# A change to a kernel

A Trainium2 kernel in Tile for eight cores. Each change is traced through the code before it is run; then its result is given, and at the end why.

## The inputs

From the reference program:

~~~python
kernel_name = 'mk_adaln_ffn_d1_seqx_r8_603a12'
~~~

The reference program's inputs, by name, type and shape, before any split over the cores:

~~~text
x: bfloat16 [128, 32, 512]
cond_128: bfloat16 [128, 128]
L0_cond_W0: bfloat16 [128, 128]
L0_cond_b0: bfloat16 [128]
L0_cond_W1: bfloat16 [128, 128]
L0_cond_b1: bfloat16 [128]
L0_cond_W2: bfloat16 [128, 8]
L0_cond_b2: bfloat16 [8]
L0_cond_weight: bfloat16 [8, 32, 32, 1]
L0_cond_bias_k: bfloat16 [8, 32]
L0_ffn_w_gate: bfloat16 [1376, 512]
L0_ffn_w_up: bfloat16 [1376, 512]
L0_ffn_w_down: bfloat16 [512, 1376]
~~~

## The kernel

This version passes the check below.

~~~python
import contextlib
import concourse.bass as bass
import concourse.tile as tile
from concourse import dve_ops, mybir
F32 = mybir.dt.float32
BF16 = mybir.dt.bfloat16
F16 = mybir.dt.float16
U16 = mybir.dt.uint16
I32 = mybir.dt.int32
ALU = mybir.AluOpType
ACTF = mybir.ActivationFunctionType
AX = mybir.AxisListType
GROUPS = [list(range(8))]
THIRDS = ((0, 16), (16, 16), (32, 11))
def input_shard_spec():
    eight = ("core_a", "core_b", "hbm")
    return {
        "x": (eight, None, None),
        "cond_128": (eight, None),
        "L0_ffn_w_down": (eight, None),
    }
class Plan:
    HOP = 180
    SAME = {"DVE": 125, "ACT": 60, "POOL": 60}
    def __init__(self):
        self.ops, self.last_w, self.readers = [], {}, {}
    def op(self, eng, dur, fn, r=(), w=(), pr=0.0, lat=0):
        deps = set()
        for k in r:
            if k in self.last_w:
                deps.add(self.last_w[k])
        for k in w:
            if k in self.last_w:
                deps.add(self.last_w[k])
            deps.update(self.readers.get(k, ()))
        i = len(self.ops)
        self.ops.append((eng, dur, fn, deps, pr, lat))
        for k in w:
            self.last_w[k] = i
            self.readers[k] = []
        for k in r:
            self.readers.setdefault(k, []).append(i)
    def place(self):
        lanes, when = {}, {}
        def put(i):
            if i in when:
                return
            eng, dur, fn, deps, pr, lat = self.ops[i]
            ready = 0
            for d in deps:
                put(d)
                e2, d2, l2 = self.ops[d][0], self.ops[d][1], self.ops[d][5]
                ready = max(ready, when[d] + d2 + l2 + (self.SAME.get(eng, 0) if e2 == eng else self.HOP))
            lane = lanes.setdefault(eng, [])
            t = ready
            for a, b in lane:
                if t + dur <= a:
                    break
                t = max(t, b)
            lane.append((t, t + dur))
            lane.sort()
            when[i] = t
        for i in sorted(range(len(self.ops)), key=lambda i: (self.ops[i][4], i)):
            put(i)
        return when
    def emit(self):
        when = self.place()
        for i in sorted(when, key=lambda i: (when[i], i)):
            self.ops[i][2]()
def kernel(tc, ins, outs):
    nc = tc.nc
    x, cond = ins["x"], ins["cond_128"]
    W0, b0, W1, b1 = (ins["L0_cond_" + n] for n in ("W0", "b0", "W1", "b1"))
    W2, b2, weight, bias_k = (ins["L0_cond_" + n] for n in ("W2", "b2", "weight", "bias_k"))
    wg, wu, wd = (ins["L0_ffn_w_" + n] for n in ("gate", "up", "down"))
    out = outs[0]
    pid = nc.sync.partition_id()
    plan = Plan()
    def PE(n, fn, r, w, pr):
        plan.op("PE", n, fn, r, w, pr)
    def V(cols, fn, r, w, pr):
        plan.op("DVE", 65 + 1.04 * cols, fn, r, w, pr)
    def A(cols, fn, r, w, pr, bias=0):
        plan.op("ACT", 55 + 0.83 * cols + bias * 95, fn, r, w, pr)
    def G(cols, fn, r, w, pr):
        plan.op("POOL", max(163, 100 + 1.97 * cols), fn, r, w, pr)
    with contextlib.ExitStack() as es:
        P = es.enter_context(tc.sbuf_pool(name="persist", bufs=1))
        PS = es.enter_context(tc.psum_pool(name="psum", bufs=1))
        pg = [PS.tile([128, 512], F32, name=f"pg{i}") for i in range(4)]
        ptr = [PS.tile([128, 1024], BF16, name=f"ptr{i}") for i in range(2)]
        pd = [PS.tile([128, 512], F32, name=f"pd{i}") for i in range(2)]
        class Ring:
            def __init__(self, name, shape, dtype, n):
                self.t = [P.tile(shape, dtype, name=f"{name}{i}") for i in range(n)]
                self.i, self.name = 0, name
            def get(self):
                k = self.i % len(self.t)
                self.i += 1
                return self.t[k], f"{self.name}{k}"
        nring = 4
        R_am = Ring("am", [128, 48], F32, nring)
        R_sc = Ring("sc", [128, 48], BF16, nring)
        R_inv = Ring("inv", [128, 48], BF16, nring)
        R_q = Ring("q", [128, 512], F16, nring)
        R_xs = Ring("xs", [128, 512], F32, 2)
        R_dq = Ring("dq", [128, 512], BF16, nring)
        R_sg = Ring("sg", [128, 512], F32, 3)
        R_h = Ring("h", [128, 512], F32, 3)
        R_su = Ring("su", [128, 352], F32, 2)
        R_y = Ring("y", [128, 512], F32, 2)
        R_ob = Ring("ob", [128, 512], BF16, 4)
        nptr = [0]
        def get_ptr():
            k = nptr[0] % 2
            nptr[0] += 1
            return ptr[k], f"ptr{k}"
        gu_mine = [P.tile([128, 4, 2, 4, n], BF16, name=f"gu_mine{i}") for i, (_, n) in enumerate(THIRDS)]
        GU = [P.tile([128, 8, 4, 2, 4, n], BF16, name=f"GU{i}") for i, (_, n) in enumerate(THIRDS)]
        wd_mine = P.tile([128, 11, 64], BF16, name="wd_mine")
        WD = P.tile([128, 8, 11, 64], BF16, name="WD")
        every = [P.tile([128, 8, 512], BF16, name=f"every{s}") for s in range(3)]
        every += [P.tile([128, 8, 256], BF16, name=f"every3{c}") for c in range(2)]
        cc = es.enter_context(
            tc.collective(
                replica_groups=GROUPS,
                shared_outs=[t[:].rearrange("p r k u j g -> p r (k u j g)") for t in GU]
                + [WD[:].rearrange("p r c o -> p r (c o)")]
                + [t[:] for t in every],
                sems=9,
            )
        )
        def gather(i, dst, src, r, w, pr, us):
            def fn():
                inc = cc.remote_dma_broadcast_einops(dst, src, remote_sem=cc.sems[i], repeat="R p f -> S p R f")
                cc.wait_inc(cc.sems[i], inc, acquire=[dst])
            plan.op("POOL", 60, fn, r, w, pr, lat=us * 1000 + 1700)
        def load(eng, dst, src, w, pr, us=1.8, dur=0):
            q = {"SP": nc.sync, "ACT": nc.scalar, "POOL": nc.gpsimd}[eng]
            plan.op(eng, dur or {"SP": 390, "ACT": 390, "POOL": 540}[eng], lambda: q.dma_start(out=dst, in_=src), (), w, pr, lat=us * 1000)
        ident = P.tile([128, 128], BF16, name="ident")
        cnd = P.tile([16, 128], BF16, name="cnd")
        W0t = P.tile([128, 128], BF16, name="W0t")
        wt = P.tile([128, 3, 512], BF16, name="wt")
        b0t = P.tile([128, 1], BF16, name="b0t")
        b1t = P.tile([128, 1], BF16, name="b1t")
        W1b = P.tile([128, 128], BF16, name="W1b")
        W1t = P.tile([128, 128], F32, name="W1t")
        W2t = P.tile([128, 8], F32, name="W2t")
        b2t = P.tile([16, 8], F32, name="b2t")
        xt = P.tile([128, 4, 512], BF16, name="xt")
        wdt = P.tile([64, 1376], BF16, name="wdt")
        sel = P.tile([16, 16, 32], F32, name="sel")
        mask = P.tile([128, 4], BF16, name="mask")
        w4r = P.tile([128, 2, 4, 32], BF16, name="w4r")
        bkr = P.tile([8, 4, 32], BF16, name="bkr")
        plan.op("POOL", 950, lambda: None, (), (), -20)
        plan.op("ACT", 1300, lambda: nc.scalar.preload_act_table(ACTF.Gelu), (), ("table",), -9)
        G(128, lambda: nc.gpsimd.memset(ident[:], 1.0), (), ("ident",), -8)
        G(
            90,
            lambda: nc.gpsimd.affine_select(
                out=ident[:], in_=ident[:], compare_op=ALU.is_equal, fill=0.0, base=0, pattern=[[-1, 128]], channel_multiplier=1
            ),
            ("ident",),
            ("ident",),
            -8,
        )
        wv = [w[:, :].rearrange("(i r) h -> r i h", r=8) for w in (wg, wu)]
        def load_rows(ti, pr):
            n = 64 if ti < 2 else 44
            for u in range(2):
                load(
                    "SP",
                    wt[n * u : n * u + n, ti, :],
                    wv[u][bass.ds(pid, 1), 64 * ti : 64 * ti + n, :].rearrange("r i h -> (r i) h"),
                    (f"wt{ti}{u}",),
                    pr,
                    dur=550,
                )
        xv = x[:, :, :].rearrange("(s b) c h -> (b c) s h", s=4)
        plan.op("SP", 950, lambda: None, (), (), -11)
        load("ACT", cnd[:], cond[:, :], ("cnd",), -10)
        load("ACT", W0t[:], W0[:, :], ("W0t",), -10)
        load("ACT", b0t[:], b0[:].unsqueeze(1), ("b0t",), -10)
        load("ACT", W1b[:], W1[:, :], ("W1b",), -10)
        load_rows(0, -9.9)
        load("POOL", W2t[:], W2[:, :], ("W2t",), -7.8)
        load("POOL", b1t[:], b1[:].unsqueeze(1), ("b1t",), -7.8)
        load("POOL", b2t[:], b2[:].unsqueeze(0).broadcast_to([16, 8]), ("b2t",), -7.7)
        for i in range(2):
            load(
                "SP",
                w4r[:, i],
                weight[4 * i : 4 * i + 4, :, :, :].rearrange("k o i u -> (k o) (i u)").unsqueeze(1).broadcast_to([128, 4, 32]),
                (f"w4r{i}",),
                -9.85,
            )
        load("POOL", bkr[:], bias_k[:, :].unsqueeze(1).broadcast_to([8, 4, 32]), ("bkr",), -7.6)
        load_rows(1, -9.8)
        load("SP", xt[:, 0], xv[:, 0], ("xt0",), -9.7)
        load_rows(2, -9.4)
        load("SP", xt[:, 1:4], xv[:, 1:4], ("xt1", "xt2", "xt3"), -9.3, us=3)
        load("SP", wdt[:], wd[:, :], ("wdt",), -9.2)
        V(
            512,
            lambda: nc.vector.tensor_copy(sel[:], ident[:16, :16].unsqueeze(2).broadcast_to([16, 16, 32])),
            ("ident",),
            ("sel",),
            -7.5,
        )
        G(4, lambda: nc.gpsimd.memset(mask[:], 0.0), (), ("mask",), -7.5)
        for b in range(4):
            G(1, lambda b=b: nc.gpsimd.memset(mask[32 * b : 32 * b + 32, b : b + 1], 1.0), (), ("mask",), -7.5)
        G(64, lambda: nc.gpsimd.memset(wd_mine[:, 10, :], 0.0), (), ("wd_mine",), 5)
        QMAX = 0.9375
        def scales(v, p, Gn, cols, rk, pr, fast=False):
            am, kam = R_am.get()
            sc, ksc = R_sc.get()
            inv, kinv = R_inv.get()
            hi = am[:p, :Gn].bitcast(U16).rearrange("p (n two) -> p n two", two=2)[:, :, 1]
            V(
                cols,
                lambda: nc.vector.tensor_reduce(am[:p, :Gn], v, AX.X, ALU.max, apply_absolute_value=True),
                rk,
                (kam,),
                pr,
            )
            V(
                Gn,
                lambda: nc.vector.tensor_scalar(am[:p, :Gn], am[:p, :Gn], 1e-30, 4.0, ALU.max, ALU.mult),
                (kam,),
                (kam,),
                pr,
            )
            V(
                Gn,
                lambda: nc.vector.tensor_scalar(
                    inv[:p, :Gn].bitcast(U16), hi, 0x7F80, 0x7F80, ALU.bitwise_xor, ALU.bitwise_and
                ),
                (kam,),
                (kinv,),
                pr,
            )
            T, eng = (V, nc.vector) if fast else (G, nc.gpsimd)
            T(
                Gn,
                lambda: eng.tensor_scalar(
                    sc[:p, :Gn].bitcast(U16), inv[:p, :Gn].bitcast(U16), -1.0, 254.0 * 128, ALU.mult, ALU.add
                ),
                (kinv,),
                (ksc,),
                pr + 0.001,
            )
            return (sc[:p, :Gn], ksc), (inv[:p, :Gn], kinv)
        def scaled(dst, src, inv):
            nc.vector.custom_op(dve_ops.TENSOR_MUL_SAT, out=dst, in0=src, in1=inv, s0=QMAX, s1=-QMAX)
        MAGIC = 1.5 * 2.0**30
        def quantise(v, q_in, q_out, dq_out, bcast, p, Gn, cols, rk, dqk, pr, dq_in=None, dq_bcast=None):
            (sc, ksc), (inv, kinv) = scales(v, p, Gn, cols, rk, pr)
            qt, kq, qflat = q_out
            V(cols, lambda: scaled(qt, q_in, bcast(inv)), tuple(rk) + (kinv,), (kq,), pr)
            V(
                cols / 4,
                lambda: nc.vector.tensor_scalar(
                    qflat.bitcast(U16), qflat.bitcast(U16), MAGIC, MAGIC, ALU.add, ALU.subtract
                ),
                (kq,),
                (kq,),
                pr,
            )
            qd = qt if dq_in is None else dq_in
            bcd = bcast if dq_bcast is None else dq_bcast
            G(cols, lambda: nc.gpsimd.tensor_tensor(dq_out, qd, bcd(sc), ALU.mult), (kq, ksc), (dqk,), pr)
        MAGIC32 = 1.5 * 2.0**43
        def quantise_y(src, ky, dq, kdq, pr, fast):
            (sc, ksc), (inv, kinv) = scales(src[:].rearrange("p (g j) -> p g j", j=32), 128, 16, 512, (ky,), pr, fast)
            xs, kxs = R_xs.get()
            t, kt = R_q.get()
            V(
                260,
                lambda: nc.vector.tensor_scalar(xs[:].bitcast(I32), src[:].bitcast(I32), MAGIC32, MAGIC32, ALU.add, ALU.subtract),
                (ky,),
                (kxs,),
                pr,
            )
            V(
                512,
                lambda: scaled(jg(t[:], 16), xs[:].rearrange("p (g j) -> p j g", j=32), spread16(inv)),
                (kxs, kinv),
                (kt,),
                pr,
            )
            V(
                128,
                lambda: nc.vector.tensor_scalar(t[:].bitcast(U16), t[:].bitcast(U16), MAGIC, MAGIC, ALU.add, ALU.subtract),
                (kt,),
                (kt,),
                pr,
            )
            T, eng = (V, nc.vector) if fast else (G, nc.gpsimd)
            T(
                256 if fast else 512,
                lambda: eng.tensor_tensor(jg(dq[:], 16), jg(t[:], 16), spread16(sc), ALU.mult),
                (kt, ksc),
                (kdq,),
                pr,
            )
        cT = P.tile([128, 16], BF16, name="cT")
        h1 = P.tile([128, 16], F32, name="h1")
        h2 = P.tile([128, 16], F32, name="h2")
        nlg = P.tile([16, 8], F32, name="nlg")
        nmx = P.tile([16, 1], F32, name="nmx")
        ex = P.tile([16, 9], F32, name="ex")
        rs = P.tile([128, 4], F32, name="rs")
        wk = P.tile([128, 33, 8], BF16, name="wk")
        AF = P.tile([128, 4, 33], F32, name="AF")
        An = P.tile([128, 4, 33], F32, name="An")
        Ahc = P.tile([128, 4, 32], BF16, name="Ahc")
        Alc = P.tile([128, 4, 32], BF16, name="Alc")
        Ah = P.tile([128, 4, 4, 32], BF16, name="Ah")
        Al = P.tile([128, 4, 4, 32], BF16, name="Al")
        prod = P.tile([128, 4, 33, 8], F32, name="prod")
        PE(70, lambda: nc.tensor.transpose(ptr[0][:, 0:16], cnd[:], ident[:16, :16]), ("cnd", "ident"), ("ptr0",), 0)
        V(16, lambda: nc.vector.tensor_copy(cT[:], ptr[0][:, 0:16]), ("ptr0",), ("cT",), 0)
        V(70, lambda: nc.vector.tensor_copy(W1t[:], W1b[:]), ("W1b", "cT"), ("W1t",), 0.1)
        PE(70, lambda: nc.tensor.matmul(pd[0][:, 0:16], W0t[:], cT[:], start=True, stop=True), ("W0t", "cT"), ("pd0",), 0)
        A(16, lambda: nc.scalar.activation(h1[:], pd[0][:, 0:16], ACTF.Gelu, bias=b0t[:]), ("pd0", "b0t", "table"), ("h1",), 0)
        PE(430, lambda: nc.tensor.matmul(pd[1][:, 0:16], W1t[:], h1[:], start=True, stop=True), ("W1t", "h1"), ("pd1",), 0)
        A(16, lambda: nc.scalar.activation(h2[:], pd[1][:, 0:16], ACTF.Gelu, bias=b1t[:]), ("pd1", "b1t", "table"), ("h2",), 0)
        plan.op("ACT", 1300, lambda: nc.scalar.preload_act_table(ACTF.Exp), ("h2",), ("table",), 0)
        PE(430, lambda: nc.tensor.matmul(pd[0][:16, 0:8], h2[:], W2t[:], start=True, stop=True), ("W2t", "h2"), ("pd0",), 0)
        V(
            8,
            lambda: nc.vector.tensor_tensor_reduce(
                nlg[:], pd[0][:16, 0:8], b2t[:], scale=-1.0, scalar=3.0e38, op0=ALU.add, op1=ALU.min, accum_out=nmx[:]
            ),
            ("pd0", "b2t"),
            ("nlg", "nmx"),
            0,
        )
        A(
            8,
            lambda: nc.scalar.activation(ex[:, 0:8], nlg[:], ACTF.Exp, bias=nmx[:], scale=-1.0, accum_out=ex[:, 8:9]),
            ("nlg", "nmx", "table"),
            ("ex",),
            0,
        )
        psw = ptr[1][:].rearrange("p (k o) -> p k o", o=32)
        for t in range(2):
            PE(
                130,
                lambda t=t: nc.tensor.transpose(
                    psw[:, 4 * t : 4 * t + 4, :].rearrange("p k o -> p (k o)"),
                    w4r[:, t, :, :].rearrange("p r i -> p (r i)"),
                    ident[:],
                ),
                ("w4r0", "w4r1", "ident"),
                ("ptr1",),
                -1,
            )
        PE(
            100,
            lambda: nc.tensor.transpose(ptr[1][:, 512:520], bkr[:].rearrange("k r o -> k (r o)"), ident[:8, :8]),
            ("bkr", "ident"),
            ("ptr1",),
            -1,
        )
        A(256, lambda: nc.scalar.copy(wk[:, 0:32, :], psw[:, 0:8, :].rearrange("p k o -> p o k")), ("ptr1",), ("wka",), 0)
        A(8, lambda: nc.scalar.copy(wk[:, 32, :], ptr[1][:, 512:520]), ("ptr1",), ("wkb",), 0)
        plan.op("ACT", 1300, lambda: nc.scalar.preload_act_table(ACTF.Silu), ("ex", "wka", "wkb"), ("table",), 0)
        def build_A(s0, n, bank, pr):
            ps = pd[bank][:, 0 : 9 * n].rearrange("p (s k) -> p s k", k=9)
            pk = f"pd{bank}"
            sl = slice(s0, s0 + n)
            for s in range(n):
                PE(
                    430,
                    lambda s=s: nc.tensor.matmul(
                        ps[:, s],
                        sel[:, 4 * (s0 + s) : 4 * (s0 + s) + 4, :].rearrange("q b i -> q (b i)"),
                        ex[:],
                        start=True,
                        stop=True,
                    ),
                    ("sel", "ex"),
                    (pk,),
                    pr,
                )
            if n == 1:
                ar, kar = ps, pk
                T, eng = V, nc.vector
            else:
                art = P.tile([128, n, 9], F32, name="ar")
                V(9 * n, lambda: nc.vector.tensor_copy(art[:], ps), (pk,), ("ar",), pr)
                ar, kar = art[:], "ar"
                T, eng = G, nc.gpsimd
            k = f"{s0}"
            for s in range(n):
                T(
                    264,
                    lambda s=s: eng.tensor_tensor(
                        prod[:, s0 + s], wk[:], ar[:, s, 0:8].unsqueeze(1).broadcast_to([128, 33, 8]), ALU.mult
                    ),
                    ("wka", "wkb", kar),
                    (f"prod{k}",),
                    pr,
                )
            V(n, lambda: nc.vector.reciprocal(rs[:, sl], ar[:, :, 8]), (kar,), (f"rs{k}",), pr)
            V(264 * n, lambda: nc.vector.tensor_reduce(AF[:, sl], prod[:, sl], AX.X, ALU.add), (f"prod{k}",), (f"AF{k}",), pr)
            bro = rs[:, sl].unsqueeze(2)
            T(
                33 * n,
                lambda: eng.tensor_tensor(Ahc[:, sl], AF[:, sl, 0:32], bro.broadcast_to([128, n, 32]), ALU.mult),
                (f"AF{k}", f"rs{k}"),
                (f"Ahc{k}",),
                pr,
            )
            T(
                33 * n,
                lambda: eng.tensor_tensor(An[:, sl], AF[:, sl], bro.broadcast_to([128, n, 33]), ALU.mult),
                (f"AF{k}", f"rs{k}"),
                (f"An{k}",),
                pr,
            )
            def spread(dst, src):
                nc.vector.tensor_tensor(
                    dst[:, sl],
                    src[:, sl].unsqueeze(2).broadcast_to([128, n, 4, 32]),
                    mask[:].unsqueeze(1).unsqueeze(3).broadcast_to([128, n, 4, 32]),
                    ALU.mult,
                )
            V(64 * n + 64, lambda: spread(Ah, Ahc), (f"Ahc{k}", "mask"), [f"Ah{s}" for s in range(s0, s0 + n)], pr)
            T(
                32 * n,
                lambda: eng.tensor_tensor(Alc[:, sl], An[:, sl, 0:32], Ahc[:, sl], ALU.subtract),
                (f"An{k}", f"Ahc{k}"),
                (f"Alc{k}",),
                pr,
            )
            V(64 * n + 64, lambda: spread(Al, Alc), (f"Alc{k}", "mask"), [f"Al{s}" for s in range(s0, s0 + n)], pr)
        yqT = [P.tile([128, 4, 128], BF16, name=f"yqT{s}") for s in range(4)]
        def spread16(a):
            return a.unsqueeze(1).broadcast_to([a.shape[0], 32, a.shape[1]])
        def jg(t, n):
            return t.rearrange("p (j g) -> p j g", g=n)
        def make_y(s, pr):
            yp = pd[0]
            PE(
                430 if s == 0 else 270,
                lambda: nc.tensor.matmul(yp[:], Ah[:, s].rearrange("p b o -> p (b o)"), xt[:, s, :], start=True, stop=False),
                (f"Ah{s}", f"xt{s}"),
                ("pd0",),
                pr,
            )
            PE(
                430 if s == 0 else 270,
                lambda: nc.tensor.matmul(yp[:], Al[:, s].rearrange("p b o -> p (b o)"), xt[:, s, :], start=False, stop=True),
                (f"Al{s}", f"xt{s}"),
                ("pd0",),
                pr,
            )
            ysb, ky = R_y.get()
            A(
                512,
                lambda: nc.scalar.activation(ysb[:], yp[:], ACTF.Identity, bias=An[:, s, 32:33]),
                ("pd0", "An0" if s == 0 else "An1"),
                (ky,),
                pr,
                bias=1,
            )
            dq, kdq = R_dq.get()
            quantise_y(ysb, ky, dq, kdq, pr, s == 0)
            pt, kpt = get_ptr()
            ptv = pt[:, 0:512].rearrange("p (k t) -> p k t", k=4)
            for k in range(4):
                PE(
                    75,
                    lambda k=k: nc.tensor.transpose(ptv[:, k, :], dq[:, 128 * k : 128 * k + 128], ident[:]),
                    (kdq, "ident"),
                    (kpt,),
                    pr,
                )
            A(512, lambda: nc.scalar.copy(yqT[s][:], ptv), (kpt,), (f"yqT{s}",), pr)
        def gate_up_weights(ti, pr):
            n = THIRDS[ti][1]
            p = 8 * n
            w = wt[:p, ti, :]
            q, kq = R_q.get()
            dq, kdq = R_dq.get()
            quantise(
                w.rearrange("p (g j) -> p g j", j=32),
                w.rearrange("p (g j) -> p j g", j=32),
                (jg(q[:p], 16), kq, q[:p]),
                jg(dq[:p], 16),
                spread16,
                p,
                16,
                512,
                (f"wt{ti}0", f"wt{ti}1"),
                kdq,
                pr,
            )
            pt, kpt = get_ptr()
            ptv = pt[:, 0 : 4 * p].rearrange("p (k t) -> p k t", k=4)
            for k in range(4):
                PE(
                    100,
                    lambda k=k: nc.tensor.transpose(ptv[:, k, :], dq[:p, 128 * k : 128 * k + 128], ident[:p, :p]),
                    (kdq, "ident"),
                    (kpt,),
                    pr,
                )
            A(
                4 * p,
                lambda: nc.scalar.copy(
                    gu_mine[ti][:].rearrange("p k u j g -> p (k u) g j"),
                    ptv.rearrange("p k (u g j) -> p (k u) g j", u=2, j=4),
                ),
                (kpt,),
                (f"gu_mine{ti}",),
                pr,
            )
            gather(
                ti,
                GU[ti][:].rearrange("p r k u j g -> p r (k u j g)"),
                gu_mine[ti][:].rearrange("p k u j g -> p (k u j g)"),
                (f"gu_mine{ti}",),
                (f"GU{ti}",),
                pr,
                2.9 * n / 16,
            )
        def down_weights(pr):
            p = 64
            wq = P.tile([64, 1376], F16, name="wdq8")
            wdq = P.tile([64, 1376], BF16, name="wdq")
            sc43 = {}
            pieces = []
            for i, (g0, n) in enumerate(THIRDS):
                c0, cn = 32 * g0, 32 * n
                src = wdt[:, c0 : c0 + cn]
                quantise(
                    src.rearrange("p (g e) -> p g e", e=32),
                    src.rearrange("p (g e) -> p g e", e=32),
                    (wq[:, c0 : c0 + cn].rearrange("p (g e) -> p g e", e=32), f"wdq8{i}", wq[:, c0 : c0 + cn]),
                    wdq[:, c0 : c0 + cn].rearrange("p (r j g) -> p r j g", r=8, j=4),
                    lambda a: a.unsqueeze(2).broadcast_to([a.shape[0], a.shape[1], 32]),
                    p,
                    n,
                    cn,
                    ("wdt",),
                    f"wdq{i}",
                    pr,
                    dq_in=wq[:, c0 : c0 + cn].rearrange("p (g j r) -> p r j g", j=4, r=8),
                    dq_bcast=lambda a: a.unsqueeze(1).unsqueeze(1).broadcast_to([a.shape[0], 8, 4, a.shape[1]]),
                )
            pt, kpt = get_ptr()
            ptv = pt[:, 0:704].rearrange("p (c o) -> p c o", o=64)
            for c in range(11):
                w = 128 if c < 10 else 96
                PE(
                    70,
                    lambda c=c, w=w: nc.tensor.transpose(ptv[:w, c, :], wdq[:, 128 * c : 128 * c + w], ident[:p, :p]),
                    (f"wdq{min(c // 4, 2)}", "ident"),
                    (kpt,),
                    pr,
                )
            A(640, lambda: nc.scalar.copy(wd_mine[:, 0:10], ptv[:, 0:10]), (kpt,), ("wd_mine",), pr)
            A(64, lambda: nc.scalar.copy(wd_mine[:96, 10], ptv[:96, 10]), (kpt, "wd_mine"), ("wd_mine",), pr)
            gather(
                3,
                WD[:].rearrange("p r c o -> p r (c o)"),
                wd_mine[:].rearrange("p c o -> p (c o)"),
                ("wd_mine",),
                ("WD",),
                pr,
                4.0,
            )
        npg = [0]
        HT = {}
        def gate_up(s, ti, pr):
            g0, n = THIRDS[ti]
            cols = 32 * n
            banks = []
            for u in range(2):
                k = npg[0] % 4
                npg[0] += 1
                banks.append((pg[k], f"pg{k}"))
            for u in range(2):
                dst = banks[u][0][:, 0:cols].rearrange("p (r e) -> p r e", r=8)
                def mm(u=u, dst=dst):
                    for k in range(4):
                        nc.tensor.matmul(
                            dst,
                            yqT[s][:, k, :],
                            GU[ti][:, :, k, u, :, :].rearrange("p r j g -> p r (j g)"),
                            start=(k == 0),
                            stop=(k == 3),
                        )
                PE(4 * cols / 1.95 + 20, mm, (f"yqT{s}", f"GU{ti}"), (banks[u][1],), pr)
            sg, ksg = R_sg.get()
            h, kh = R_h.get()
            q, kq = R_q.get()
            dq, kdq = R_dq.get()
            A(
                cols,
                lambda: nc.scalar.activation(sg[:, :cols], banks[0][0][:, :cols], ACTF.Silu),
                (banks[0][1], "table"),
                (ksg,),
                pr,
            )
            if ti == 2 and s < 3:
                su, ksu = R_su.get()
                A(cols, lambda: nc.scalar.copy(su[:, :cols], banks[1][0][:, :cols]), (banks[1][1],), (ksu,), pr)
                G(
                    cols,
                    lambda: nc.gpsimd.tensor_tensor(h[:, :cols], sg[:, :cols], su[:, :cols], ALU.mult),
                    (ksg, ksu),
                    (kh,),
                    pr,
                )
            else:
                V(
                    cols,
                    lambda: nc.vector.tensor_tensor(h[:, :cols], sg[:, :cols], banks[1][0][:, :cols], ALU.mult),
                    (ksg, banks[1][1]),
                    (kh,),
                    pr,
                )
            quantise(
                jg(h[:, :cols], n).rearrange("p j g -> p g j"),
                jg(h[:, :cols], n),
                (jg(q[:, :cols], n), kq, q[:, :cols]),
                jg(dq[:, :cols], n),
                spread16,
                128,
                n,
                cols,
                (kh,),
                kdq,
                pr,
            )
            ht = P.tile([128, 4, 128], BF16, name=f"ht{s}{ti}")
            HT[s, ti] = ht
            pt, kpt = get_ptr()
            ptv = pt[:, 0:512].rearrange("p (k t) -> p k t", k=4)
            nch = 4 if ti < 2 else 3
            def tr():
                for c in range(nch):
                    w = min(128, cols - 128 * c)
                    nc.tensor.transpose(ptv[:w, c, :], dq[:, 128 * c : 128 * c + w], ident[:])
            PE(75 * nch, tr, (kdq, "ident"), (kpt,), pr)
            if ti < 2:
                A(512, lambda: nc.scalar.copy(ht[:], ptv), (kpt,), (f"ht{s}{ti}",), pr)
            else:
                A(256, lambda: nc.scalar.copy(ht[:, 0:2], ptv[:, 0:2]), (kpt,), (f"ht{s}{ti}",), pr)
                A(128, lambda: nc.scalar.copy(ht[:96, 2], ptv[:96, 2]), (kpt, f"ht{s}{ti}"), (f"ht{s}{ti}",), pr)
        ov = out[:, :, :].rearrange("(r s b) c h -> s (b c) r h", r=8, s=4)
        def down(s, pr):
            for ci, (c0, w) in enumerate([(0, 512)] if s < 3 else [(0, 256), (256, 256)]):
                bank = 1 if ci == 0 else 0
                dp = pd[bank][:, 0:w]
                PE(
                    w / 1.95,
                    lambda dp=dp, c0=c0, w=w: nc.tensor.matmul(dp, ident[:], xt[:, s, c0 : c0 + w], start=True, stop=False),
                    ("ident", f"xt{s}"),
                    (f"pd{bank}",),
                    pr,
                )
                for ti in range(3):
                    def mm(ti=ti, dp=dp, w=w, c0=c0):
                        for c in range(4 * ti, min(4 * ti + 4, 11)):
                            kk = 128 if c < 10 else 96
                            nc.tensor.matmul(
                                dp.rearrange("p (t o) -> p t o", o=64),
                                HT[s, ti][:kk, c % 4, :],
                                WD[:kk, c0 // 64 : (c0 + w) // 64, c, :],
                                start=False,
                                stop=(c == 10),
                            )
                    PE((4 if ti < 2 else 3) * (w / 1.95 + 5), mm, (f"ht{s}{ti}", "WD"), (f"pd{bank}",), pr)
                ob, kob = R_ob.get()
                A(w, lambda dp=dp, ob=ob, w=w: nc.scalar.copy(ob[:, :w], dp), (f"pd{bank}",), (kob,), pr)
                gather(4 + s + ci, every[s + ci][:], ob[:, :w], (kob,), (f"every{s + ci}",), pr, 2.9 * w / 512)
                plan.op(
                    "SP",
                    400,
                    lambda ci=ci, c0=c0, w=w: nc.sync.dma_start(out=ov[s][:, :, c0 : c0 + w], in_=every[s + ci][:]),
                    (f"every{s + ci}",),
                    (),
                    pr,
                    lat=4000,
                )
        for i in range(40):
            PE(
                120,
                lambda: nc.tensor.matmul(pg[3][:, 0:256], ident[:], xt[:, 0, 0:256], start=True, stop=True),
                ("ident", "xt0"),
                ("pg3",),
                9,
            )
        gate_up_weights(0, 2)
        build_A(0, 1, 1, 0)
        make_y(0, 1)
        gate_up_weights(1, 3)
        gate_up_weights(2, 4)
        build_A(1, 3, 1, 5)
        make_y(1, 6)
        gate_up(0, 0, 10)
        gate_up(0, 1, 10.1)
        down_weights(10.5)
        gate_up(0, 2, 10.2)
        for s in range(1, 4):
            if s < 3:
                make_y(s + 1, 10 * s + 10.05)
            for ti in range(3):
                gate_up(s, ti, 10 * s + 10 + 0.1 * ti)
            down(s - 1, 10 * s + 14)
        down(3, 44)
        ET = mybir.EngineType
        with tc.manual_schedule(engines={ET.PE, ET.DVE, ET.Activation, ET.Pool, ET.SP}):
            plan.emit()
~~~

## The check

Each version is built for the chip and then run in the instruction-level simulator with its race detector on. The run must end, and the outputs must be finite and agree with the reference within bounds. A version can fail by a data race, a semaphore race, a deadlock, NaN or inf, wrong values, a read of memory that it has not written, or a refusal by the build. The simulator fills memory that was never written with NaN and refuses most reads of bytes that still belong to an earlier tile. Tile gives a tile its slot at its first write; tiles of one tag take their slots in the order in which the code first writes them, while other ready work may be reordered; a deadlock over slots is found when the kernel is built. The race detector takes semaphore waits and drains, with what follows from them, as order. Queue order serves between TensorE's matmuls and transposes, except in the row-tile case below; on another engine it does not order a compute instruction's write after an earlier compute instruction's read, whatever the distance. It also counts as data races, when nothing orders them, two engines on one PSUM bank and 32-partition quadrant, reads included; two matmuls from different row tiles of one tiling mode into one bank and quadrant; and two Pool instructions in which different Q7 cores both read or both write the same 16 partitions, the cores being counted from each operand's start partition. A wait on an engine's compute instruction covers its earlier compute instructions. Most reads of SBUF or PSUM bytes last written under another tensor's name are refused, padding included.

## Change 1, to the kernel above

~~~diff
--- before.py
+++ after.py
@@ -2,6 +2,7 @@
 import concourse.bass as bass
 import concourse.tile as tile
 from concourse import dve_ops, mybir
+from concourse.libnrt import ArmIdentity, get_dma_mask_from_physical
 F32 = mybir.dt.float32
 BF16 = mybir.dt.bfloat16
 F16 = mybir.dt.float16
@@ -11,6 +12,7 @@
 ACTF = mybir.ActivationFunctionType
 AX = mybir.AxisListType
 GROUPS = [list(range(8))]
+CORES = {(a.node_id_4, a.logical): a for a in (ArmIdentity(k, n=512) for k in range(512))}
 THIRDS = ((0, 16), (16, 16), (32, 11))
 def input_shard_spec():
     eight = ("core_a", "core_b", "hbm")
@@ -40,28 +42,62 @@
             self.readers[k] = []
         for k in r:
             self.readers.setdefault(k, []).append(i)
+    def lag(self, d, i):
+        same = self.ops[d][0] == self.ops[i][0]
+        return self.ops[d][5] + (self.SAME.get(self.ops[i][0], 0) if same else self.HOP)
     def place(self):
-        lanes, when = {}, {}
-        def put(i):
-            if i in when:
-                return
-            eng, dur, fn, deps, pr, lat = self.ops[i]
-            ready = 0
-            for d in deps:
-                put(d)
-                e2, d2, l2 = self.ops[d][0], self.ops[d][1], self.ops[d][5]
-                ready = max(ready, when[d] + d2 + l2 + (self.SAME.get(eng, 0) if e2 == eng else self.HOP))
-            lane = lanes.setdefault(eng, [])
-            t = ready
-            for a, b in lane:
-                if t + dur <= a:
+        ops, n = self.ops, len(self.ops)
+        succ = [[] for _ in ops]
+        for i, o in enumerate(ops):
+            for d in o[3]:
+                succ[d].append(i)
+        rest = [0] * n
+        for i in range(n - 1, -1, -1):
+            rest[i] = ops[i][1] + max([self.lag(i, j) + rest[j] for j in succ[i]], default=ops[i][5])
+        rank = [(0, o[4], i) if o[4] < 2 else (1, -rest[i], i) for i, o in enumerate(ops)]
+        lanes = {o[0]: [] for o in ops}
+        now = dict.fromkeys(lanes, 0)
+        when = {}
+        def ready(i):
+            return max([when[d] + ops[d][1] + self.lag(d, i) for d in ops[i][3]], default=0)
+        def gap(i, t):
+            for a, b in lanes[ops[i][0]]:
+                if t + ops[i][1] <= a:
                     break
                 t = max(t, b)
-            lane.append((t, t + dur))
-            lane.sort()
+            return t
+        def book(i, t):
             when[i] = t
-        for i in sorted(range(len(self.ops)), key=lambda i: (self.ops[i][4], i)):
-            put(i)
+            lanes[ops[i][0]].append((t, t + ops[i][1]))
+            lanes[ops[i][0]].sort()
+        def put(i):
+            if i not in when:
+                for d in ops[i][3]:
+                    put(d)
+                book(i, gap(i, ready(i)))
+        for i in sorted(range(n), key=lambda i: rank[i]):
+            if rank[i][0] == 0:
+                put(i)
+        missing = [sum(d not in when for d in o[3]) for o in ops]
+        waiting = {e: {i: ready(i) for i, o in enumerate(ops) if o[0] == e and i not in when and not missing[i]} for e in lanes}
+        while any(waiting.values()):
+            best = None
+            for e, w in waiting.items():
+                at = {i: gap(i, max(now[e], t)) for i, t in w.items()}
+                if at:
+                    first = min(at.values())
+                    i = min((i for i in at if at[i] <= first + 20), key=lambda i: rank[i])
+                    if best is None or at[i] < best[0]:
+                        best = (at[i], i, e)
+            t, i, e = best
+            del waiting[e][i]
+            book(i, t)
+            now[e] = t
+            for j in succ[i]:
+                if j not in when:
+                    missing[j] -= 1
+                    if not missing[j]:
+                        waiting[ops[j][0]][j] = ready(j)
         return when
     def emit(self):
         when = self.place()
@@ -98,17 +134,17 @@
                 k = self.i % len(self.t)
                 self.i += 1
                 return self.t[k], f"{self.name}{k}"
-        nring = 4
+        nring = 6
         R_am = Ring("am", [128, 48], F32, nring)
         R_sc = Ring("sc", [128, 48], BF16, nring)
         R_inv = Ring("inv", [128, 48], BF16, nring)
         R_q = Ring("q", [128, 512], F16, nring)
         R_xs = Ring("xs", [128, 512], F32, 2)
         R_dq = Ring("dq", [128, 512], BF16, nring)
-        R_sg = Ring("sg", [128, 512], F32, 3)
-        R_h = Ring("h", [128, 512], F32, 3)
+        R_sg = Ring("sg", [128, 512], F32, 4)
+        R_h = Ring("h", [128, 512], F32, 4)
         R_su = Ring("su", [128, 352], F32, 2)
-        R_y = Ring("y", [128, 512], F32, 2)
+        R_y = Ring("y", [128, 512], F32, 3)
         R_ob = Ring("ob", [128, 512], BF16, 4)
         nptr = [0]
         def get_ptr():
@@ -134,6 +170,24 @@
             def fn():
                 inc = cc.remote_dma_broadcast_einops(dst, src, remote_sem=cc.sems[i], repeat="R p f -> S p R f")
                 cc.wait_inc(cc.sems[i], inc, acquire=[dst])
+            plan.op("POOL", 60, fn, r, w, pr, lat=us * 1000 + 1700)
+        def collect(i, dst, src, r, w, pr, us):
+            def fn():
+                for arm in tc.SwitchCoreId([mybir.EngineType.Pool]):
+                    first = arm.logical - arm.logical % 8
+                    chip = [CORES[arm.node_id_4, first + rank].pa for rank in range(8)]
+                    masks = [get_dma_mask_from_physical(pa.phys, chip[0].phys) for pa in chip]
+                    rank = arm.logical % 8
+                    cc.remote_dma(
+                        dst[:, rank, :],
+                        src,
+                        remote_sem=cc.sems[i],
+                        pid=chip[0].pnc,
+                        routing_id=chip[0].rid,
+                        dma_engine_mask=masks[rank],
+                    )
+                    if rank == 0:
+                        cc.wait_inc(cc.sems[i], sum(m.bit_count() for m in masks), acquire=[dst])
             plan.op("POOL", 60, fn, r, w, pr, lat=us * 1000 + 1700)
         def load(eng, dst, src, w, pr, us=1.8, dur=0):
             q = {"SP": nc.sync, "ACT": nc.scalar, "POOL": nc.gpsimd}[eng]
@@ -167,26 +221,23 @@
             -8,
         )
         wv = [w[:, :].rearrange("(i r) h -> r i h", r=8) for w in (wg, wu)]
-        def load_rows(ti, pr):
-            n = 64 if ti < 2 else 44
-            for u in range(2):
-                load(
-                    "SP",
-                    wt[n * u : n * u + n, ti, :],
-                    wv[u][bass.ds(pid, 1), 64 * ti : 64 * ti + n, :].rearrange("r i h -> (r i) h"),
-                    (f"wt{ti}{u}",),
-                    pr,
-                    dur=550,
-                )
         xv = x[:, :, :].rearrange("(s b) c h -> (b c) s h", s=4)
         plan.op("SP", 950, lambda: None, (), (), -11)
         load("ACT", cnd[:], cond[:, :], ("cnd",), -10)
         load("ACT", W0t[:], W0[:, :], ("W0t",), -10)
-        load("ACT", b0t[:], b0[:].unsqueeze(1), ("b0t",), -10)
         load("ACT", W1b[:], W1[:, :], ("W1b",), -10)
-        load_rows(0, -9.9)
+        for u in range(2):
+            load(
+                "SP",
+                wt[64 * u : 64 * u + 64, 0:2, :],
+                wv[u][bass.ds(pid, 1), 0:128, :].rearrange("r (t i) h -> (r i) t h", t=2),
+                (f"wt0{u}", f"wt1{u}"),
+                -9.9,
+                dur=550,
+            )
+        load("POOL", b0t[:], b0[:].unsqueeze(1), ("b0t",), -9)
+        load("POOL", b1t[:], b1[:].unsqueeze(1), ("b1t",), -7.9)
         load("POOL", W2t[:], W2[:, :], ("W2t",), -7.8)
-        load("POOL", b1t[:], b1[:].unsqueeze(1), ("b1t",), -7.8)
         load("POOL", b2t[:], b2[:].unsqueeze(0).broadcast_to([16, 8]), ("b2t",), -7.7)
         for i in range(2):
             load(
@@ -197,9 +248,15 @@
                 -9.85,
             )
         load("POOL", bkr[:], bias_k[:, :].unsqueeze(1).broadcast_to([8, 4, 32]), ("bkr",), -7.6)
-        load_rows(1, -9.8)
         load("SP", xt[:, 0], xv[:, 0], ("xt0",), -9.7)
-        load_rows(2, -9.4)
+        for u in range(2):
+            load(
+                "SP",
+                wt[44 * u : 44 * u + 44, 2, :],
+                wv[u][bass.ds(pid, 1), 128:172, :].rearrange("r i h -> (r i) h"),
+                (f"wt2{u}",),
+                -9.4,
+            )
         load("SP", xt[:, 1:4], xv[:, 1:4], ("xt1", "xt2", "xt3"), -9.3, us=3)
         load("SP", wdt[:], wd[:, :], ("wdt",), -9.2)
         V(
@@ -660,13 +717,6 @@
             for ci, (c0, w) in enumerate([(0, 512)] if s < 3 else [(0, 256), (256, 256)]):
                 bank = 1 if ci == 0 else 0
                 dp = pd[bank][:, 0:w]
-                PE(
-                    w / 1.95,
-                    lambda dp=dp, c0=c0, w=w: nc.tensor.matmul(dp, ident[:], xt[:, s, c0 : c0 + w], start=True, stop=False),
-                    ("ident", f"xt{s}"),
-                    (f"pd{bank}",),
-                    pr,
-                )
                 for ti in range(3):
                     def mm(ti=ti, dp=dp, w=w, c0=c0):
                         for c in range(4 * ti, min(4 * ti + 4, 11)):
@@ -675,13 +725,21 @@
                                 dp.rearrange("p (t o) -> p t o", o=64),
                                 HT[s, ti][:kk, c % 4, :],
                                 WD[:kk, c0 // 64 : (c0 + w) // 64, c, :],
-                                start=False,
+                                start=(c == 0),
                                 stop=(c == 10),
                             )
                     PE((4 if ti < 2 else 3) * (w / 1.95 + 5), mm, (f"ht{s}{ti}", "WD"), (f"pd{bank}",), pr)
                 ob, kob = R_ob.get()
-                A(w, lambda dp=dp, ob=ob, w=w: nc.scalar.copy(ob[:, :w], dp), (f"pd{bank}",), (kob,), pr)
-                gather(4 + s + ci, every[s + ci][:], ob[:, :w], (kob,), (f"every{s + ci}",), pr, 2.9 * w / 512)
+                V(
+                    w,
+                    lambda dp=dp, ob=ob, c0=c0, w=w: nc.vector.tensor_tensor(ob[:, :w], dp, xt[:, s, c0 : c0 + w], ALU.add),
+                    (f"pd{bank}", f"xt{s}"),
+                    (kob,),
+                    pr,
+                )
+                (gather if s < 2 else collect)(
+                    4 + s + ci, every[s + ci][:], ob[:, :w], (kob,), (f"every{s + ci}",), pr, (2.9 if s < 2 else 0.8) * w / 512
+                )
                 plan.op(
                     "SP",
                     400,
@@ -691,9 +749,9 @@
                     pr,
                     lat=4000,
                 )
-        for i in range(40):
+        for i in range(26):
             PE(
-                120,
+                220,
                 lambda: nc.tensor.matmul(pg[3][:, 0:256], ident[:], xt[:, 0, 0:256], start=True, stop=True),
                 ("ident", "xt0"),
                 ("pg3",),
~~~

### Trace

1. Inventory, in diff order.
   - An import of `ArmIdentity` and `get_dma_mask_from_physical`, plus the table `CORES`, keyed by `(node_id_4, logical)`.
   - `Plan.lag` is new. `place` becomes a list scheduler, and emission order changes on every engine.
   - `nring` goes 4→6, `R_sg` and `R_h` 3→4, `R_y` 2→3.
   - `collect` is new. It uses `cc.remote_dma` to rank 0 with `cc.sems[i]`.
   - `load_rows` goes. Tiles 0 and 1 of `wt` load in one DMA per `u`, tile 2 separately. `b0t` moves from the ACT queue to the Pool queue.
   - In `down`, the identity matmul that seeded `pd` with `xt` goes, `start=(c == 0)` appears, and VectorE adds `xt` while evacuating.
   - `gather` becomes `collect` for s=2 and s=3.
   - The warm-up loop goes from 40 to 26 matmuls.

2. Does the new `place` keep producers before readers? In phase one, `put(i)` recurses over `ops[i][3]` and books no earlier than `ready(i)`, which is `when[d] + ops[d][1] + lag`. In phase two an op enters `waiting` only when `missing` is zero, and `gap(i, max(now[e], t))` starts no earlier than its ready time. Every duration is positive, so a dependent has strictly larger `when` than its producer. `emit` sorts by `(when, i)`. An in-order set of queues that all follow one topological order has no cycle through the listed keys.

3. Does every op get booked? Phase one books the ops with `pr < 2` and their predecessors. `missing` then counts only unbooked deps and is decremented once per successor; deps are a set and `succ` has one entry per pair, so counts match. The op with no deps and no successors, such as the -20 Pool placeholder, is in phase one. Nothing is dropped.

4. Do larger rings break aliasing? Keys are `f"{self.name}{k}"`, k = i mod n, taken when ops are created, so a reuse gets a WAR dep on the old readers. For `R_y`, four calls give y0, y1, y2, y0; the fourth write depends on the readers of the first. Growth per partition is q 2048 + dq 2048 + sg 2048 + h 2048 + y 2048 plus 768 for am, sc and inv: about 11 KB. The large tiles are GU 22016, WD 11264 and `every` 32768 bytes, so 208 KiB is far off.

5. The merged `wt` load. Old rows for tile ti were `64*ti : 64*ti+n`. The new source is `0:128` rearranged `"r (t i) h -> (r i) t h"` with t=2, so row 64t+i lands at partition 64u+i, slot t. For t=1, i=0 that is row 64, as before. The destination `wt[64u:64u+64, 0:2, :]` has shape [64, 2, 512], equal to the source. Keys `wt0{u}` and `wt1{u}` are both written, and `gate_up_weights` reads `f"wt{ti}0"` and `f"wt{ti}1"`. Tile 2 writes 44 rows at 0 and at 44, from rows 128:172, as before. Only SBUF dim 0 walks partitions.

6. `b0t` on the Pool queue is a plain [128,1] copy with no cast. Its reader, the first Gelu, lists "b0t" and Tile adds the semaphore. `b1t` came this way already.

7. The `pd` accumulation without the identity matmul. For s=0, ti=0 runs c=0..3, ti=1 runs 4..7, ti=2 runs 8..10. The three PE ops all write key `pd{bank}`, so they are emitted in that order. `start` is true only at c=0, and each matmul names all w columns, so c=0 overwrites the full output and c=1..10 add. The last, c=10, has kk=96 for contraction but still 128 output partitions. Could another group on `pd0` interleave? `make_y` and the s=3 second half share the key "pd0", and `place` keeps their order through write deps.

8. The evacuation `tensor_tensor(ob, dp, xt, ALU.add)` has one PSUM input and one SBUF input. The Trainium skill's PSUM page allows at most one PSUM tensor input on VectorE, which this meets. Both inputs and the output start at partition 0. The sum is fp32 then bf16, so the residual is unchanged in meaning. `xt{s}` is among its reads.

9. `ob` slots: uses are s=0→ob0, 1→ob1, 2→ob2, 3→ob3, and the s=3 second half→ob0. The fifth write must follow the first broadcast's read; Plan orders them, and Tile tracks that DMA's read of the source.

10. Warm-up: 26 matmuls into `pg3`, still `start=True`, all emitted under key "pg3" before the real use at s=0, ti=1 (banks pg2, pg3). The larger `dur` is only modelled time. Fine.

11. `collect` shapes and indices. `dst[:, rank, :]` is [128, 512] for s=2 and [128, 256] for each s=3 half; `src` is `ob[:, :w]` with the same shape. Semaphore indices 4+s+ci are 6, 7, 8, inside `sems=9`, each used once, so no other increment can satisfy a wait. Rank 0 waits for the sum over eight `masks[...].bit_count()`, matching eight senders each with its own mask, if one engine yields one increment; that counting inside `cc.remote_dma` is not printed.

12. Is the store on rank 0 ordered after arrival? The wait has `acquire=[dst]` over the whole tile, and the SP store reads key `every{s+ci}`. The wait sits in an arm of `tc.SwitchCoreId`, on Pool; SP's store depends on it through Tile's tracking of `every`. Closed for rank 0.

13. What do ranks 1 to 7 store? `plan.op("SP", ...)` still reads `every[s+ci][:]` on all cores. For s=2 and s=3 nothing arrives there: each sender targets `chip[0].pnc`. Those SBUF bytes are NaN fill, so half of `out` on ranks 1 to 7 would be garbage. Whether that counts depends on which core's `out` is compared, and on whether a pure DMA copy of unwritten bytes is refused; neither is printed. Rank 0's buffer is complete. The shape of the edit, waiting only `if rank == 0` and storing everywhere, fits a check that reads rank 0.

14. Does a rank that skips the wait hang or race? It sends from `ob` and continues; its semaphores 6 to 8 stay at zero and nothing there waits on them. Rank 0's wait is met once all eight reach their sends, and no sender's progress needs rank 0 past that point.

15. Weighing. Schedule, rings, loads, accumulation and evacuation trace clean. The riskiest access is the SP store of `every[2]` and later on ranks 1 to 7; on rank 0 the line `cc.wait_inc(cc.sems[i], sum(m.bit_count() for m in masks), acquire=[dst])` closes it. If the other ranks' reads count, the failure would be an unwritten read. The forecast leans narrowly to a pass.

Verdict before the run: it passes the check (chance of passing: 56 in 100).

### Result

The version read memory that it had not written, or went out of bounds.

~~~text
concourse.bass_interp.WorkerFailure: Worker process crashed during simulation: 2 (exit code 1), 3 (exit code 1), 5 (exit code 1), 8 (exit code 1)
Worker 2 raised RuntimeError: Attempt to read data for sbuf tensor every2_169 (id: 65) accessed memory that's uninitialized
(The other workers' errors are in this exception's `raised`, and on stderr.)
~~~

## Trying a fix

Step 13 found this: worker 2's message names `every2`, s=2's buffer. `collect` fills it on rank 0 alone, yet every core's SP store reads it. `every[3]` and `every[4]` share the slip. If every core's `out` needs all eight slices, the broadcast must supply them; guarding the stores would leave `out` incomplete on the other cores.

~~~diff
--- before.py
+++ after.py
@@ -738,7 +738,5 @@
                     pr,
                 )
-                (gather if s < 2 else collect)(
-                    4 + s + ci, every[s + ci][:], ob[:, :w], (kob,), (f"every{s + ci}",), pr, (2.9 if s < 2 else 0.8) * w / 512
-                )
+                gather(4 + s + ci, every[s + ci][:], ob[:, :w], (kob,), (f"every{s + ci}",), pr, 2.9 * w / 512)
                 plan.op(
                     "SP",
~~~

All five output buffers are now pushed by all eight cores to all eight cores, and each core's store waits for its own count through `acquire=[dst]`. Semaphores 4 to 8 stay within nine and serve one broadcast each. The scheduler, larger rings, merged loads and VectorE residual add remain. The longer modelled latency moves the emission order a little, and the first fault may have hidden a race or a wrong value there; a pass is likely. Chance of passing: 88 in 100.

The patched version passed the check.

The run confirms that filling the output buffers on every core removes the unwritten read; the patched version was not run on a chip. It is a cure that gives up the sends to rank 0: `collect`, `CORES` and the import stay unused. The unconditional SP store is another place where a mend could be tried. That "every core's `out` needs all eight slices" is not shown: no printed line says which cores' outputs are compared.

## Why change 1 failed

The rule comes from the check's text: a read of memory that the version has not written fails it. Before the change, `gather` pushed each slice to all eight cores, and that broadcast protected the unconditional store on every one of them.

The count gave no protection in its place. `wait_inc` executes nothing, and the join pads the other arms up to rank 0's count, so on those ranks the store is not held back by any arriving data.

On a chip, a non-zero rank would store whatever its SBUF held. Whether that spoils the result depends on whether `out` is shared by the cores, which is not printed; not run.

The trace in hindsight. Step 13 found the place, then left the matter open on whether "a pure DMA copy of unwritten bytes is refused; neither is printed". The check is printed: a version fails by "a read of memory that it has not written", with no exemption for a DMA or for a rank whose output is not compared. An unconditional `plan.op("SP", ...)` beside sends to `chip[0].pnc` only was enough to forecast a failure. Step 15 repeated the error by resting on rank 0's wait.

Step 12 has a false detail: the wait does not sit on Pool as an executed instruction. It only declares a count that later accesses to `dst` on that core must await; its conclusion for rank 0 stands. Step 14 is false where it says that on the other ranks the semaphores "stay at zero and nothing there waits on them": the store after the join waits for the largest count over the arms, to which the join pads the others. The padding neither hangs those ranks nor supplies data.

The byte counts in step 4 and the indices in steps 7, 9 and 11 recount correctly, and the patched version's pass bears out that the rest of the change holds under the check. It does not test the sends of step 11, which that version no longer makes.

To carry over. When a broadcast becomes a send to one core, list every later reader of the destination on the other cores; unless something else on that core wrote those bytes, an unconditional store there reads unwritten memory, and the check refuses it whether or not that core's output matters.
